# A change to a kernel

A Trainium2 kernel in raw Bass. Each change is traced through the code before it is run; then its result is given, and at the end why.

## The inputs

From the reference program:

~~~python
kernel_name = 'mk_gnn_ffn_d2_gnn_r32_990f7c'
~~~

The reference program's inputs, by name, type and shape:

~~~text
x: float32 [3125, 256]
src: int32 [53125]
dst: int32 [53125]
edge_weight: float32 [53125]
L0_gnn_W1: float32 [256, 1024]
L0_gnn_b1: float32 [1024]
L0_gnn_gamma: float32 [1024]
L0_gnn_beta: float32 [1024]
L0_gnn_W2: float32 [1024, 256]
L0_gnn_b2: float32 [256]
L0_ffn_router_w: float32 [8, 256]
L0_ffn_w1: float32 [8, 256, 256]
L0_ffn_b1: float32 [8, 256]
L0_ffn_w2: float32 [8, 256, 256]
L0_ffn_b2: float32 [8, 256]
L1_gnn_W: float32 [256, 512]
L1_gnn_b: float32 [256]
L1_ffn_gate_w: float32 [256, 16]
L1_ffn_gate_b: float32 [16]
L1_ffn_w1: float32 [16, 256, 512]
L1_ffn_b1: float32 [16, 512]
L1_ffn_w2: float32 [16, 512, 256]
L1_ffn_b2: float32 [16, 256]
L1_ffn_gamma: float32 [256]
L1_ffn_beta: float32 [256]
~~~

## The kernel

This version passes the check below. Parts that the changes do not touch are left out, as marked.

~~~python
import concourse.bass as bass
from concourse import mybir
from contextlib import ExitStack
fp32 = mybir.dt.float32
fp16 = mybir.dt.float16
i32 = mybir.dt.int32
u32 = mybir.dt.uint32
ALU = mybir.AluOpType
ACT = mybir.ActivationFunctionType
AX = mybir.AxisListType
ds = bass.ds
N = 3125
D = 256
NE = 53125
P = 125
T = N // P
DC = D // 128
# ... lines 18 to 21 left out
GROUP = 6
# ... lines 23 to 27 left out
REGION = -(-N // 128) * 128 + 128
# ... lines 29 to 37 left out
GROUP_TILES = 8
# ... lines 39 to 50 left out
def tail_tiles(experts):
    usual = 2 * N // 128 + experts // 2
    return min((4, 8), key=lambda tail: -(-(usual + 1 - tail) // GROUP_TILES) * GROUP_TILES + tail)
def moe_tiles(experts):
    most = (2 * N - experts) // 128 + experts
    tail = tail_tiles(experts)
    return -(-(most - tail) // GROUP_TILES) * GROUP_TILES + tail
def gnn_moe(nc, x, src, dst, edge_weight, L0_gnn_W1, L0_gnn_b1, L0_gnn_gamma, L0_gnn_beta, L0_gnn_W2,
# ... lines 59 to 63 left out
    MOST_TILES = max(moe_tiles(E0), moe_tiles(E1))
    ctx = ExitStack()
    with ctx:
# ... lines 67 to 86 left out
        xn16_dram = dram("xn16_dram", [N, 2 * D], fp16)
        xn_dram = dram("xn_dram", [N, D])
# ... lines 89 to 92 left out
        slots_in = dram("slots_in", [max(E0, E1) * REGION + 128, D + 2])
        y_dram = dram("y_dram", [2 * N + 128 * MOST_TILES, D])
# ... lines 95 to 98 left out
        arena = sb("arena", [128, 32768])
        work = sb("work", [128, 4104])
        def view(t, at, dims, parts=128, half=False):
            size = 1
            for d in dims:
                size *= d
            flat = t[0:parts, at:at + size // 2].bitcast(fp16) if half else t[0:parts, at:at + size]
            names = "abcd"[:len(dims)]
            if len(dims) == 1:
                return flat
            return flat.rearrange(f"p ({' '.join(names)}) -> p {' '.join(names)}",
                                  **{n: d for n, d in zip(names, dims)})
        h1T = view(arena, 0, [HC, N])
        ROWS = HC * N
# ... lines 113 to 139 left out
        before = sb("before", [P, P])
# ... lines 141 to 201 left out
        def chain(eng, s):
            n = [0]
            def link(ins):
                n[0] += 1
                ins.then_inc(s, 1)
                eng.wait_ge(s, n[0])
# ... lines 208 to 238 left out
        def _(sp):
# ... lines 240 to 243 left out
            for b in range(T // U):
                for p0, p1 in ((0, 112), (112, P)):
                    sp.dma_start(xres[p0:p1, b * U:(b + 1) * U, :], x_rows[p0:p1, b * U:(b + 1) * U, :]).then_inc(s_x[b], 16)
# ... lines 247 to 259 left out
            for b in range(T // U):
# ... lines 261 to 264 left out
                for p0, p1 in ((0, 112), (112, P)):
                    sp.dma_start(xn_rows[p0:p1, b * U:(b + 1) * U, :], x16[p0:p1, b * U:(b + 1) * U, 0:2 * D]).then_inc(s_xn, 16)
# ... lines 267 to 303 left out
        def _(pool):
# ... lines 305 to 330 left out
            pool.iota(region_row[:, :], [[REGION, 16]], base=0, channel_multiplier=0,
# ... lines 332 to 389 left out
        def _(dve):
# ... lines 391 to 419 left out
            dve.sem_inc(s_table, 1)
# ... lines 421 to 444 left out
            dve.sem_inc(s_ready, 1)
# ... lines 446 to 479 left out
        def first_graph_dense(s_evac):
# ... lines 481 to 483 left out
            GROUP = 3
            KG = KS // GROUP
            SLOTS = 4
# ... lines 487 to 515 left out
            def when_dense(eng, body):
                eng.wait_ge(s_ready, 1)
                n = eng.value_load(rounds[0:1, 1:2], min_val=0, max_val=1)
                with eng.If(n > 0):
                    body()
            @dense.sync
            def _(sp):
                def body():
                    for k in range(NG):
# ... lines 525 to 533 left out
                        at = sp.value_load(starts[0:1, GW[k]:GW[k] + 1], min_val=0, max_val=NE)
                        for to, frm in ((win_src, src_pad), (win_dst, dst_pad)):
                            sp.dma_start(to[:, k % 3, :], frm[ds(at, WIN)].rearrange("(p j) -> p j", j=KS)).then_inc(s_meta[k % 3], 16)
# ... lines 537 to 539 left out
            def _(pool):
                pool.wait_ge(s_xn, 32 * (T // U))
                def body():
                    nc.gpsimd.memset(rows16[:, 0:SLOTS * GROUP, 2 * D:2 * D + 1], 1.0).then_inc(s_one, 1)
                    for n in range(NG * KG):
# ... lines 545 to 549 left out
                        for i in range(GROUP):
                            slot = n % SLOTS * GROUP + i
                            nc.gpsimd.indirect_dma_start(
                                out=rows16[:, slot, 0:2 * D], out_offset=None, in_=xn16_dram[:, :],
                                in_offset=bass.IndirectOffsetOnAxis(ap=win_src[:, k % 3, GROUP * q + i:GROUP * q + i + 1], axis=0)).then_inc(s_row[slot], 16)
                when_dense(pool, body)
            @dense.vector
            def _(dve):
# ... lines 558 to 596 left out
                def statistics(g, m):
                    first, width = place(g)
                    dve.wait_ge(s_post, g * HC + m + 1)
                    nc.vector.bn_stats(bn6[:, m, g, :], h1T[:, m, first * P:first * P + width])
# ... lines 601 to 629 left out
            def _(pe):
                def gathered(n):
# ... lines 632 to 635 left out
                    for i in range(GROUP):
                        slot = n % SLOTS * GROUP + i
                        pe.wait_ge(s_row[slot], 16 * (n // SLOTS + 1))
                        mask = edge_masks[:, n % 2 * GROUP + i, :]
                        nc.tensor.matmul(psum[2][0:P, 0:D + 1], mask, rows16[:, slot, D:2 * D + 1], start=(q == 0 and i == 0), stop=False)
                        last = nc.tensor.matmul(psum[2][0:P, 0:D], mask, rows16[:, slot, 0:D], start=False, stop=(q == KG - 1 and i == GROUP - 1))
# ... lines 642 to 713 left out
            def _(act):
# ... lines 715 to 732 left out
                def biased(g, m):
                    n = g * HC + m
                    first, width = place(g)
                    act.wait_ge(s_proj, n + 1)
                    nc.scalar.activation(h1T[:, m, first * P:first * P + width], psum[4 + n % 2][:, 0:width], ACT.Identity,
# ... lines 738 to 756 left out
        def first_graph_general(s_evac, built):
            GROUP = 3
            KG = KS // GROUP
            RING = 3
# ... lines 761 to 768 left out
            def windows(eng, body, behind=None, ahead=None):
                n = eng.value_load(rounds[0:1, 2:3], min_val=0, max_val=ROUNDS)
                with eng.If(n > 0):
                    if ahead is not None:
                        ahead()
                    with eng.Fori(0, n) as r:
                        with eng.Fori(0, T // U) as b:
# ... lines 776 to 779 left out
            def _(sp):
                def body(r, b, rb):
                    for w in range(U):
                        sp.wait_ge(s_used, (rb * U + w + 1) * KG)
                        sp.sem_inc(s_went_sp, 1)
                        at = sp.value_load(starts[0:1, ds(b * U + w, 1)], min_val=0, max_val=NE)
                        at = sp.snap(at + r * WIN)
                        for to, frm in ((meta_src, src_pad), (meta_dst, dst_pad)):
                            sp.dma_start(to[:, w, :], frm[ds(at, WIN)].rearrange("(p j) -> p j", j=KS)).then_inc(s_meta[w], 16)
                windows(sp, body)
            @general.gpsimd
            def _(pool):
# ... lines 792 to 794 left out
                def body(r, b, rb):
                    for w in range(U):
                        x = rb * U + w
                        pool.wait_ge(s_meta[w], (rb + 1) * 32)
                        pool.sem_inc(s_went, 1)
                        for j in range(KS):
                            if j % GROUP == 0:
                                pool.wait_ge(s_used, FREE + (x - 1) * KG + j // GROUP + 1)
                                pool.sem_inc(s_went, 1)
# ... lines 804 to 806 left out
                windows(pool, body, ahead=one)
            @general.vector
            def _(dve):
                dve.sem_inc(s_sum, 1)
                dve.sem_inc(s_post, 1)
                def body(r, b, rb):
                    def masks(w, q):
                        x = rb * U + w
                        if q == 0:
                            dve.wait_ge(s_meta[w], (rb + 1) * 32)
                            nc.vector.tensor_scalar(dst_local[:, w, :], meta_dst[:, w, :], node_base[:, ds(b * U + w, 1)], None,
# ... lines 818 to 824 left out
                    def add(w):
# ... lines 826 to 831 left out
                        nc.vector.tensor_tensor(summed[:, w % 2, 0:D], acc[0:P, 0:D], tok[:, ds(b * U + w, 1), :],
                                                ALU.add).then_inc(s_sum, 1)
                        nc.vector.tensor_tensor(degree[:, ds(b * U + w, 1)], acc[0:P, D:D + 1], degree[:, ds(b * U + w, 1)],
                                                ALU.add).then_inc(s_sum, 1)
                    def bias(w):
                        g = rb * U + w
                        for q in range(2):
                            dve.wait_ge(s_proj, 2 * g + q + 1)
                            nc.vector.tensor_tensor(
                                h1T[:, 4 * q:4 * q + 4, ds((b * U + w) * P, P)],
# ... lines 842 to 857 left out
            def _(pe):
                pe.sem_inc(s_used, FREE)
                pe.sem_inc(s_t, 1)
# ... lines 861 to 897 left out
                windows(pe, body, ahead=one)
            @general.scalar
            def _(act):
                act.sem_inc(s_kept, 1)
                def body(r, b, rb):
                    for w in range(U):
                        g = rb * U + w
                        act.wait_ge(s_sum, 1 + (g + 1) * 2)
                        nc.scalar.copy(tok[:, ds(b * U + w, 1), :], summed[:, w % 2:w % 2 + 1, 0:D]).then_inc(s_kept, 1)
# ... lines 907 to 910 left out
        def second_graph_dense():
# ... lines 912 to 914 left out
            GROUP = 3
            KG = KS // GROUP
            RING = 6
# ... lines 918 to 920 left out
            SLOTS = ND * PARTS
# ... lines 922 to 951 left out
            def when_dense(eng, body):
                n = eng.value_load(rounds[0:1, 1:2], min_val=0, max_val=1)
                with eng.If(n > 0):
                    body()
            @dense.sync
            def _(sp):
                def body():
                    for k in range(NG):
                        if k >= 3:
                            sp.wait_ge(s_used, (k - 2) * KG)
                        at = sp.value_load(starts[0:1, GW[k]:GW[k] + 1], min_val=0, max_val=NE)
                        for to, frm in ((win_src, src_pad), (win_dst, dst_pad), (win_ew, ew_pad)):
                            sp.dma_start(to[:, k % 3, :], frm[ds(at, WIN)].rearrange("(p j) -> p j", j=KS)).then_inc(s_meta[k % 3], 16)
                when_dense(sp, body)
            @dense.gpsimd
            def _(pool):
                def body():
                    for n in range(NG * KG):
# ... lines 970 to 974 left out
                        for i in range(GROUP):
                            slot = n % RING * GROUP + i
                            nc.gpsimd.indirect_dma_start(
                                out=ring[:, slot, :], out_offset=None, in_=xn_dram[:, :],
                                in_offset=bass.IndirectOffsetOnAxis(ap=win_src[:, k % 3, GROUP * q + i:GROUP * q + i + 1], axis=0)).then_inc(s_row[slot], 16)
# ... lines 980 to 1028 left out
            def _(pe):
                def gathered(n):
# ... lines 1031 to 1034 left out
                    for i in range(GROUP):
                        slot = n % RING * GROUP + i
                        pe.wait_ge(s_row[slot], 16 * (n // RING + 1))
                        last = nc.tensor.matmul(psum[2][0:P, 0:D], edge_w[:, n % MASKS_AHEAD * GROUP + i, :], ring[:, slot, :],
# ... lines 1039 to 1090 left out
            def _(act):
# ... lines 1092 to 1119 left out
                def body():
# ... lines 1121 to 1123 left out
                    source = act.value_load(i_first[0:1, 0:1], min_val=0, max_val=N - 1)
                    act.dma_start(g_col[:, :], xn_dram[ds(source, 1), :].rearrange("a (c p) -> p (a c)", p=128),
# ... lines 1126 to 1139 left out
        def second_graph_general():
# ... lines 1141 to 1154 left out
            def windows(eng, body, ahead=None, behind=None):
                n = eng.value_load(rounds[0:1, 2:3], min_val=0, max_val=ROUNDS)
                with eng.If(n > 0):
                    if ahead is not None:
                        ahead()
                    with eng.Fori(0, n) as r:
                        with eng.Fori(0, T // U) as b:
# ... lines 1162 to 1166 left out
            def _(sp):
                def body(r, g, t, w, rb):
                    sp.wait_ge(s_used, FREE + (g - U + 1) * GROUPS)
                    sp.sem_inc(s_went_sp, 1)
                    sp.wait_ge(s_t, TURNED + g - U + 1)
                    sp.sem_inc(s_went_sp, 1)
                    at = sp.value_load(starts[0:1, ds(t, 1)], min_val=0, max_val=NE)
                    at = sp.snap(at + r * WIN)
                    for to, frm in ((meta_src, src_pad), (meta_dst, dst_pad), (meta_ew, ew_pad)):
                        sp.dma_start(to[:, w, :], frm[ds(at, WIN)].rearrange("(p j) -> p j", j=KS)).then_inc(s_meta[w], 16)
                    sp.dma_start(fbuf[:, w, :], xn_dram[ds(t * P, P), :]).then_inc(s_meta[w], 16)
                windows(sp, body)
            @general.gpsimd
            def _(pool):
                def body(r, g, t, w, rb):
                    pool.wait_ge(s_meta[w], (rb + 1) * META)
                    pool.sem_inc(s_went_pool, 1)
                    for j in range(KS):
                        if j % GROUP == 0:
                            pool.wait_ge(s_used, FREE + (g - 1) * GROUPS + j // GROUP + 1)
                            pool.sem_inc(s_went_pool, 1)
# ... lines 1188 to 1192 left out
            def _(dve):
# ... lines 1194 to 1196 left out
                dve.sem_inc(s_sum, 1)
                dve.sem_inc(s_relu, 1)
                def body(r, g, t, w, rb):
                    dve.wait_ge(s_meta[w], (rb + 1) * META)
                    nc.vector.tensor_scalar(dst_local[:, w, :], meta_dst[:, w, :], node_base[:, ds(t, 1)], None,
# ... lines 1202 to 1214 left out
                    nc.vector.tensor_tensor(summed[:, w % 2, 0:D], psum[w % 2][0:P, 0:D], tok[:, ds(t, 1), :],
                                            ALU.add).then_inc(s_sum, 1)
                    dve.wait_ge(s_sum, 1 + g + 1)
                    nc.vector.tensor_scalar(hm[:, w % 2, :], summed[:, w % 2, 0:D], rdegree[:, ds(t, 1)], None,
# ... lines 1219 to 1223 left out
                    nc.vector.scalar_tensor_tensor(x3[:, ds(t, 1), :], relu_in[:, w % 2:w % 2 + 1, :], 0.0,
                                                   xres[:, ds(t, 1), :], ALU.max, ALU.add).then_inc(s_x3, 1)
# ... lines 1226 to 1230 left out
            def _(pe):
                pe.sem_inc(s_used, FREE)
                pe.sem_inc(s_t, TURNED)
# ... lines 1234 to 1256 left out
            def _(act):
                def first_source():
                    source = act.value_load(i_first[0:1, 0:1], min_val=0, max_val=N - 1)
                    act.dma_start(g_col[:, :], xn_dram[ds(source, 1), :].rearrange("a (c p) -> p (a c)", p=128),
                                  allow_slow_non_contiguous=True).then_inc(s_first, 16)
                    act.wait_ge(s_first, 16)
                act.sem_inc(s_kept, 1)
                def body(r, g, t, w, rb):
                    act.wait_ge(s_sum, 1 + g + 1)
                    nc.scalar.copy(tok[:, ds(t, 1), :], summed[:, w % 2:w % 2 + 1, 0:D]).then_inc(s_kept, 1)
                    act.wait_ge(s_t, TURNED + g + 1)
                    nc.scalar.copy(hT[:, 0:DC, :], psum[2][:, 0:DC * P].rearrange("p (c n) -> p c n", c=DC))
                    for c in range(DC):
                        scaled = nc.scalar.activation(hT[:, DC + c, :], psum[2][:, (DC + c) * P:(DC + c + 1) * P], ACT.Copy,
                                                      scale=g_col[:, c:c + 1])
                    scaled.then_inc(s_ht, 1)
                windows(act, body, first_source)
            return general
        def dispatch(layer, E, F, w1, w2, softmax_first, s_tiles, s_weights, s_routed):
# ... lines 1276 to 1282 stand in the diff
            def span(b):
                return range(EDGE[b], EDGE[b + 1])
            w1s, w2s, early = expert_weights(layer, E, F)
            pools = [[work, 1600, 4096], [arena, 31400, 32768]] if first else [[arena, 26624, 32768]]
            def small(dims, parts=P, dt=fp32):
                size = 1
                for d in dims:
                    size *= d
                size += size % 2
                pool = next(p for p in pools if p[1] + size <= p[2])
                v = view(pool[0], pool[1], dims, parts)
                pool[1] += size
                return v if dt is fp32 else v.bitcast(dt)
            ysum = view(work, 0, [2, D], P)
# ... lines 1297 to 1303 left out
            nibble = small([NT], 1); word = small([NT // 4], 1); filled = small([1], 1)
            wts, pos_in, comb, tile_word, tile_row, pad_row = routing(E)
            def over(a, n=T, p=P):
                return a.unsqueeze(1).broadcast_to([p, n, E])
            s_w2 = sem("s_w2"); s_wl = sem("s_wl"); s_bn = sem("s_bn"); s_bns = sem("s_bns"); s_norm = sem("s_norm")
            s_y = sem("s_y"); s_ycopy = sem("s_ycopy"); s_x = sem("s_x"); s_xl = [sem(f"s_xl{b}") for b in range(B)] if first else []; s_st = sem("s_st"); s_var = sem("s_var")
            s_sq = sem("s_sq"); s_rs = sem("s_rs"); s_tok = sem("s_tok"); s_lt = sem("s_lt"); s_lc = sem("s_lc")
            s_lg = sem("s_lg"); s_lgr = sem("s_lgr"); s_both = sem("s_both"); s_rank = sem("s_rank"); s_rkr = sem("s_rkr")
            s_pos = sem("s_pos"); s_total = sem("s_total"); s_own = sem("s_own"); s_top = sem("s_top"); s_shift = sem("s_shift")
            s_ex = sem("s_ex"); s_sc = sem("s_sc"); s_pad = sem("s_pad"); s_padrow = sem("s_padrow"); s_cum = sem("s_cum"); s_zero = sem("s_zero")
            block = Programs()
            @block.sync
            def _(sp):
# ... lines 1317 to 1331 stand in the diff
                sp.wait_ge(s_wl, 16 * (E + early))
                if first:
                    for b in range(B):
                        sp.wait_ge(s_xl[b], 32)
                    sp.wait_ge(s_zero, 3)
                sp.wait_ge(s_padrow, 1)
                for e in range(E):
                    row = sp.value_load(pad_row[0:1, e:e + 1], min_val=e * REGION, max_val=e * REGION + N)
                    sp.dma_start(slots_in[ds(row, 128), :], zero_rows[:, :]).then_inc(s_pad, 16)
                sp.dma_start(slots_in[E * REGION:E * REGION + 128, :], zero_rows[:, :]).then_inc(s_pad, 16)
                sp.wait_ge(s_pad, 16 * (E + 1))
            @block.scalar
            def _(act):
                def batch_norm(b):
                    for m in range(HC):
                        part = h1T[:, m, EDGE[b] * P:EDGE[b + 1] * P]
                        nc.scalar.activation(part, part, ACT.Relu, bias=bn_shift[:, m:m + 1],
                                             scale=bn_scale[:, m:m + 1]).then_inc(s_norm, 1)
                if first:
                    act.dma_start(b2g_bc, L0_gnn_b2.partition_broadcast(128)).then_inc(s_w2, 16)
                    act.wait_ge(s_bn, HC)
                    nc.scalar.activation(bn_shift[:, :], bnmv[:, :, 1], ACT.Sqrt, bias=eps[:, :]).then_inc(s_bns, 1)
                    act.wait_ge(s_bn, HC + 4)
                    batch_norm(0)
                    batch_norm(1)
                def roots(b):
                    act.wait_ge(s_var, EDGE[b + 1])
                    nc.scalar.activation(mean_v[:, EDGE[b]:EDGE[b + 1]], mv[:, EDGE[b]:EDGE[b + 1], 1], ACT.Sqrt,
# ... lines 1360 to 1366 left out
                if first:
# ... lines 1368 to 1383 left out
            def _(pool):
                if first:
# ... lines 1386 to 1389 left out
                for t in range(T):
                    if t in EDGE:
                        pool.wait_ge(s_pos, batch_of[t] + 1)
                    for k in range(2):
                        nc.gpsimd.indirect_dma_start(
                            out=slots_in[:, :], out_offset=bass.IndirectOffsetOnAxis(ap=pos_in[:, t, k:k + 1], axis=0),
                            in_=tok_t[:, t, :], in_offset=None).then_inc(s_sc, 16)
                pool.wait_ge(s_sc, 16 * 2 * T)
                pool.sem_inc(s_routed, 1)
            @block.tensor
            def _(pe):
                def product(t):
                    if t >= 2:
                        pe.wait_ge(s_ycopy, t - 1)
                    for m in range(HC):
                        if t in EDGE:
# ... lines 1406 to 1408 left out
                    last.then_inc(s_y, 1)
                def logits(t):
                    b = batch_of[t]
                    pe.wait_ge(s_lc, t + 1)
                    if t in EDGE and b >= 2:
                        pe.wait_ge(s_lgr, b - 1)
                    for c in range(DC):
                        last = nc.tensor.matmul(psum[4 + b % 2][0:P, (t - EDGE[b]) * E:(t - EDGE[b] + 1) * E], tT[:, t % 4, c, :],
                                                gateT[layer][:, c, :], start=(c == 0), stop=(c == DC - 1))
                    last.then_inc(s_lg, 1)
                def transposes_and_logits(b):
                    for t in span(b):
# ... lines 1421 to 1427 left out
                        if t not in EDGE:
                            logits(t - 1)
                    logits(EDGE[b + 1] - 1)
                def ranks(b):
                    pe.wait_ge(s_cum, EDGE[b + 1])
# ... lines 1433 to 1435 left out
                    nc.tensor.matmul(to, before[:, :], both[:, EDGE[b]:EDGE[b + 1], :].rearrange("p t e -> p (t e)"), start=True, stop=False)
                    last = nc.tensor.matmul(to, ones[0:P, 0:P], cum[:, EDGE[b]:EDGE[b + 1], :].rearrange("p t e -> p (t e)"), start=False, stop=True)
                    last.then_inc(s_rank, 1)
                if first:
                    pe.wait_ge(s_w2, 32)
                if first:
# ... lines 1442 to 1462 left out
            def _(dve):
                link = chain(dve, s_own)
                def residual(t):
                    if first:
                        if t in EDGE:
                            dve.wait_ge(s_xl[batch_of[t]], 32)
                        dve.wait_ge(s_y, t + 1)
# ... lines 1470 to 1479 left out
                def normalise(b):
                    dve.wait_ge(s_sq, b + 1)
                    nc.vector.reciprocal(rstd[:, EDGE[b]:EDGE[b + 1]], mean_v[:, EDGE[b]:EDGE[b + 1]]).then_inc(s_rs, 1)
# ... lines 1483 to 1486 left out
                def choose(b):
                    r, n_b = slice(EDGE[b], EDGE[b + 1]), len(span(b))
                    dve.wait_ge(s_lg, EDGE[b + 1])
                    pt = psum[4 + b % 2][0:P, 0:n_b * E].rearrange("p (t e) -> p t e", e=E)
                    if first:
# ... lines 1492 to 1497 left out
                    for n, t in enumerate(span(b)):
                        dve.wait_ge(s_top, 2 * EDGE[b] + n + 1)
                        nc.vector.max_index(i8[:, t, :], v8[:, t, :], lg[:, t, :]).then_inc(s_top, 1)
                    dve.wait_ge(s_top, 2 * EDGE[b + 1])
# ... lines 1502 to 1510 left out
                def places(b):
                    r, n_b = slice(EDGE[b], EDGE[b + 1]), len(span(b))
# ... lines 1513 to 1520 left out
                if first:
# ... lines 1522 to 1530 left out
                    dve.wait_ge(s_w2, 32)
                link(nc.vector.memset(cum[:, 0, :], 0.0))
                if first:
# ... lines 1534 to 1601 left out
                link(nc.vector.scalar_tensor_tensor(tcount, tcount, -float(E * REGION), valid, ALU.add, ALU.mult))
                link(nc.vector.tensor_scalar(tile_row[:, 0:NT], tcount, float(E * REGION), None, ALU.add))
                dve.sem_inc(s_tiles, 1)
# ... lines 1605 to 1616 left out
                dve.sem_inc(s_weights, 1)
            return block
        def experts_stage(layer, E, F, w1, w2, act_fn, s_tiles, s_weights, s_routed, s_result, s_sum, s_v):
            NT = moe_tiles(E)
            FC = F // 128
            eb = EB0 if layer == 0 else EB1
            w1s, w2s, early = expert_weights(layer, E, F)
            _, _, _, tile_word, tile_row, _ = routing(E)
            G = GROUP_TILES
            TAIL = tail_tiles(E)
            S = 4
            LEAST = -(-(-(-2 * N // 128) - TAIL) // G)
            assert G % S == 0 and TAIL % S == 0
            xin = view(work, 0, [S, D + 2])
            xT = view(work, S * (D + 2), [S, D])
# ... lines 1632 to 1635 left out
            assert AHEAD < LEAST and AHEAD * (G // 2) * ROWS_EACH >= T
# ... lines 1637 to 1640 left out
            s_xi = [sem(f"s_xi_{w}") for w in range(S)]
# ... lines 1642 to 1644 left out
            s_gb = sem("s_gb"); s_te = sem("s_te"); s_ix = sem("s_ix"); s_pay = sem("s_pay"); s_spare = sem("s_spare"); s_table = sem("s_table"); s_w2l = sem("s_w2l"); s_went = sem("s_went"); s_stored = sem("s_stored")
            block = Programs()
            def groups(eng, body, engine=None, ahead=0):
                def step(i, count, more):
                    experts = []
                    if engine is not None:
                        _, words = nc.values_load_multi_w_load_instructions(
                            tile_word[0:1, ds(i * (G // 4), count // 4)], engines=(engine,), min_val=0, max_val=(1 << 16) - 1)
                        experts = [eng.snap((words[w // 4] >> 4 * (w % 4)) & (E - 1)) for w in range(count)]
                    body(i, experts, count, more)
                n = eng.value_load(tile_groups[0:1, 0:1], min_val=LEAST, max_val=(NT - TAIL) // G)
                for i in range(ahead):
                    step(i, G, True)
# ... lines 1658 to 1672 stand in the diff
                for e in range(early, E):
                    sp.dma_start(w2s[:, e * FC * D:(e + 1) * FC * D].rearrange("p (c d) -> p c d", c=FC),
                                 w2[e].rearrange("(c p) d -> p c d", p=128)).then_inc(s_w2l, 16)
                if layer == 0:
                    sp.dma_start(wraw, L1_gnn_W.rearrange("(o p) i -> p o i", p=128)).then_inc(s_v, 16)
                def body(i, experts, count, more):
                    for w in range(count):
                        if more or w + S < count:
                            sp.wait_ge(s_xt, i * G + w + 1)
# ... lines 1682 to 1688 stand in the diff
                if layer == 1:
                    sp.wait_ge(s_gb, 16)
            @block.tensor
            def _(pe):
                def x_transposes(i, w):
                    pe.wait_ge(s_xi[w % S], (i * (G // S) + w // S + 1) * 16)
                    for c in range(DC):
                        at = (w % 2) * D + c * 128
                        last = nc.tensor.transpose(psum[4 + w % S // 2][:, at:at + 128], xin[:, w % S, c * 128:(c + 1) * 128], ident[:, :])
                    last.then_inc(s_xt, 1)
                pe.wait_ge(s_tiles, 1)
                nc.tensor.matmul(psum[7][:, 0:NT], ones[0:1, 0:128], tile_e[:, 0:NT], start=True, stop=True).then_inc(s_te, 1)
# ... lines 1701 to 1709 stand in the diff
                        for c in range(DC):
                            last = nc.tensor.matmul(psum[w % S][:, 0:F], xT[:, w % S, c * 128:(c + 1) * 128],
                                                    w1s[:, ds(experts[w] * (DC * F) + c * F, F)], start=(c == 0), stop=(c == DC - 1))
                        last.then_inc(s_h, 1)
                    def hidden_transposes(w):
                        pe.wait_ge(s_hc, i * G + w + 1)
                        for c in range(FC):
                            last = nc.tensor.transpose(psum[w % S][:, c * 128:(c + 1) * 128], hN[:, w % 2, c * 128:(c + 1) * 128], ident[:, :])
                        last.then_inc(s_g, 1)
                    def second_product(w):
                        pe.wait_ge(s_gc, S + i * G + w + 1)
                        pe.wait_ge(s_oc, i * (G // 2) + w // 2 + 1)
                        for c in range(FC):
                            last = nc.tensor.matmul(psum[6 + w % S // 2][:, (w % 2) * D:(w % 2) * D + D],
                                                    hTt[:, w % 2, c * 128:(c + 1) * 128],
                                                    w2s[:, ds(experts[w] * (FC * D) + c * D, D)], start=(c == 0), stop=(c == FC - 1))
# ... lines 1726 to 1728 left out
                    hidden_transposes(0)
                    for w in range(count):
                        if w + 2 < count:
                            first_product(w + 2)
                        if w + 1 < count:
                            hidden_transposes(w + 1)
                        if w == 0:
                            if early < E:
                                pe.wait_ge(s_w2l, 16 * (E - early))
                            pe.wait_ge(s_te, 2)
                        second_product(w)
                        if w % 2 == 0 and (more or w + S < count):
                            x_transposes(i, w + S)
# ... lines 1742 to 1753 stand in the diff
                        act.wait_ge(s_g, 2 + i * G + w + 1)
                        act.wait_ge(s_o2, i * G + w + 1)
                        for c in range(FC):
                            last = nc.scalar.activation(hTt[:, w % 2, c * 128:(c + 1) * 128], psum[w % S][:, c * 128:(c + 1) * 128], act_fn,
                                                        bias=vecs[:, ds(experts[w] * FC + (eb + c), 1)])
                        last.then_inc(s_gc, 1)
                groups(act, body, mybir.EngineType.Activation)
            @block.vector
            def _(dve):
                dve.sem_inc(s_oc, 2)
                dve.wait_ge(s_te, 1)
                nc.vector.tensor_copy(expert_of[:, 0:NT], psum[7][:, 0:NT]).then_inc(s_te, 1)
                dve.wait_ge(s_te, 2)
                dve.wait_ge(s_spare, 1)
                def xT_copy(i, w):
                    dve.wait_ge(s_xt, i * G + w + 2)
                    dve.wait_ge(s_h, i * G + w + 2)
                    nc.vector.tensor_copy(xT[:, w % S:w % S + 2, :],
                                          psum[4 + w % S // 2][:, :].rearrange("p (w d) -> p w d", w=2)).then_inc(s_xc, 1)
                    dve.wait_ge(s_stored, i * (G // 2) + w // 2 + 1)
                    pair = slice(w % S, w % S + 2)
                    nc.vector.tensor_tensor(second[:, w // 2 % 2, :], xin[:, pair, D + 1], expert_of[:, ds(i * G + w, 2)], ALU.is_equal).then_inc(s_pay, 1)
                    nc.vector.tensor_tensor(first_row[:, w // 2 % 2, :], xin[:, pair, D], spare_row[:, ds(i * G + w, 2)], ALU.min).then_inc(s_pay, 1)
                    dve.wait_ge(s_pay, i * G + w + 2)
                    last = nc.vector.tensor_tensor(y_row[:, w % G:w % G + 2], first_row[:, w // 2 % 2, :], second[:, w // 2 % 2, :], ALU.add)
                    last.then_inc(s_ix, 1)
                for w in range(0, S, 2):
                    xT_copy(0, w)
                def body(i, experts, count, more):
                    def hidden_copy(w):
                        dve.wait_ge(s_h, S + i * G + w + 1)
                        dve.wait_ge(s_g, i * G + w + 1)
                        nc.vector.tensor_copy(hN[:, w % 2, 0:F], psum[w % S][:, 0:F]).then_inc(s_hc, 1)
                    def result_copy(q):
                        dve.wait_ge(s_o2, 2 + i * G + 2 * q + 2)
                        dve.wait_ge(s_stored, 2 + i * (G // 2) + q + 1)
# ... lines 1790 to 1792 left out
                    for w in range(count):
# ... lines 1794 to 1797 left out
                        elif more or w + S < count:
                            xT_copy(i, w + S)
                groups(dve, body)
            @block.gpsimd
            def _(pool):
                pool.iota(spare_row, [[128, MOST_TILES]], base=2 * N, channel_multiplier=1,
                          allow_small_or_imprecise_dtypes=True).then_inc(s_spare, 1)
                pool.sem_inc(s_stored, 4)
# ... lines 1806 to 1811 left out
                def body(i, experts, count, more):
                    for q in range(count // 2):
                        pool.wait_ge(s_oc, 2 + i * (G // 2) + q + 1)
                        pool.sem_inc(s_went, 1)
                        for w in range(2):
                            nc.gpsimd.indirect_dma_start(
                                out=y_dram[:, :], out_offset=bass.IndirectOffsetOnAxis(ap=y_row[:, 2 * q + w:2 * q + w + 1], axis=0),
                                in_=y_out[:, q % 2, w, :], in_offset=None).then_inc(s_yo[q % 2], 16)
                        if isinstance(i, int) and i < AHEAD:
                            for t in range(ROWS_EACH * (i * (G // 2) + q), min(T, ROWS_EACH * (i * (G // 2) + q + 1))):
                                more_rows(t)
                        if q:
                            pool.wait_ge(s_yo[(q - 1) % 2], (i * (G // 4) + (q - 1) // 2 + 1) * 32)
                            pool.sem_inc(s_stored, 1)
                    pool.wait_ge(s_yo[1], (i * (G // 4) + count // 4) * 32)
                    pool.sem_inc(s_stored, 1)
                groups(pool, body, ahead=AHEAD)
                pool.sem_inc(s_result, 1)
            return block
# ... lines 1831 to 1837 stand in the diff
            combT = view(work, D, [2, 4 * P], 16)
            shift_v = view(work, D + 8 * P, [T], P)
            wts, _, comb, _, _, _ = routing(E)
            total = xres if first else tok
            def on_pool(t):
                return t % 4 < 3 if first else t % 2 == 0
            def pool_sums(t):
                return sum(on_pool(n) for n in range(t + 1))
            def dve_sums(t):
                return t + 1 - pool_sums(t)
            s_b2 = sem("s_b2"); s_gam = sem("s_gam"); s_y = [sem(f"s_y{n}") for n in range(len(LOAD) - 1)]
            s_ct = sem("s_ct"); s_cc = sem("s_cc"); s_bb = sem("s_bb"); s_scaled = sem("s_scaled"); s_one = sem("s_one")
            s_two = sem("s_two"); s_psum = sem("s_psum"); s_dsum = sem("s_dsum")
            s_st = sem("s_st"); s_var = sem("s_var"); s_sq = sem("s_sq"); s_rs = sem("s_rs"); s_shift = sem("s_shift")
            s_norm = sem("s_norm"); s_gain = sem("s_gain"); s_n = sem("s_n"); s_io = sem("s_io")
            s_vt = sem("s_vt"); s_vd = sem("s_vd"); s_wt = sem("s_wt")
# ... lines 1854 to 1867 stand in the diff
                    for p0, p1 in ((0, 112), (112, P)):
                        sp.dma_start(to[p0:p1, BATCH[b]:BATCH[b + 1], :], tok[p0:p1, BATCH[b]:BATCH[b + 1], :]).then_inc(s_io, 16)
                sp.wait_ge(s_io, 32 * B)
            @block.tensor
            def _(pe):
                def comb_transposes(g):
                    if g >= 2:
                        pe.wait_ge(s_cc, g - 1)
                    for t in range(4 * g, min(4 * g + 4, T)):
                        last = nc.tensor.transpose(psum[g % 2][0:E, (t % 4) * P:(t % 4 + 1) * P], comb[:, t, :], ident[0:P, 0:P])
                    last.then_inc(s_ct, 1)
                pe.wait_ge(s_weights, 1)
                comb_transposes(0)
                comb_transposes(1)
                if first:
# ... lines 1883 to 1899 left out
            def _(act):
                act.dma_start(b2e, b2).then_inc(s_b2, 16)
                if not first:
                    act.wait_ge(s_sum, T)
                    act.dma_start(fgam_bc, L1_ffn_gamma.partition_broadcast(128)).then_inc(s_gam, 16)
                if first:
                    act.dma_start(gb_bc, L1_gnn_b.partition_broadcast(128)).then_inc(s_v, 16)
                    act.wait_ge(s_v, 32)
                def comb_copy(g):
                    n = min(4, T - 4 * g)
                    act.wait_ge(s_ct, g + 1)
                    if g >= 2:
                        act.wait_ge(s_bb, 4 * (g - 1))
                    nc.scalar.copy(combT[0:E, g % 2, 0:n * P], psum[g % 2][0:E, 0:n * P]).then_inc(s_cc, 1)
                def roots(b):
                    act.wait_ge(s_var, BATCH[b + 1])
                    nc.scalar.activation(mean_v[:, BATCH[b]:BATCH[b + 1]], mv[:, BATCH[b]:BATCH[b + 1], 1], ACT.Sqrt,
                                         bias=eps[0:P, :]).then_inc(s_sq, 1)
                def normalise(t):
                    if t in BATCH:
# ... lines 1920 to 1925 stand in the diff
                for t in range(T):
                    loaded(act, t)
                    nc.scalar.activation(y_in[:, t, 0, :], y_in[:, t, 0, :], ACT.Copy, scale=wts[:, t, 0:1]).then_inc(s_scaled, 1)
                    if t % 4 == 3 and 4 * (t // 4 + 2) < T:
                        comb_copy(t // 4 + 2)
                    if t - 3 in BATCH[1:]:
                        roots(BATCH.index(t - 3) - 1)
                    if any(done < BATCH[b + 1] <= t - 5 for b in range(B)):
                        normalise(done)
                        done += 1
                for b in range(B):
                    if BATCH[b + 1] + 3 >= T:
                        roots(b)
# ... lines 1939 to 1942 left out
            def _(pool):
                def first_rows(t):
                    pool.wait_ge(s_scaled, t + 1)
                    pool.tensor_tensor(total[:, t, :], total[:, t, :], y_in[:, t, 0, :], ALU.add).then_inc(s_one, 1)
                def second_rows(t):
                    if on_pool(t):
                        pool.wait_ge(s_one, t + 1)
                        pool.wait_ge(s_two, t + 1)
                        pool.tensor_tensor(total[:, t, :], total[:, t, :], y_in[:, t, 1, :], ALU.add).then_inc(s_psum, 1)
# ... lines 1952 to 1957 left out
                for t in range(T):
# ... lines 1959 to 1961 left out
                    if not first and t >= BEHIND:
                        residual(t - BEHIND)
                if not first:
# ... lines 1965 to 1967 left out
            def _(dve):
                def second_scaled(t):
                    loaded(dve, t)
                    dve.wait_ge(s_bb, t + 1)
                    nc.vector.scalar_tensor_tensor(y_in[:, t, 1, :], y_in[:, t, 1, :], wts[:, t, 1:2], psum[2 + t % 4][0:P, 0:D],
                                                   ALU.mult, ALU.add).then_inc(s_two, 1)
                def second_rows(t):
                    if not on_pool(t):
                        dve.wait_ge(s_one, t + 1)
                        dve.wait_ge(s_two, t + 1)
                        nc.vector.tensor_tensor(total[:, t, :], total[:, t, :], y_in[:, t, 1, :], ALU.add).then_inc(s_dsum, 1)
# ... lines 1979 to 1998 left out
                if first:
# ... lines 2000 to 2007 left out
                for t in range(T + 3):
# ... lines 2009 to 2018 left out
                    if not first and t >= BEHIND:
                        gain(gained)
                        gained += 1
                for b in range(B):
                    if BATCH[b + 1] + 4 >= T + 3:
                        scales(b)
                    while not first and gained < BATCH[b + 1]:
                        gain(gained)
                        gained += 1
            return block
        wts_all = sb("wts", [P, T, 2]); pos_in_all = sb("pos_in", [P, T, 2], i32)
        tile_word_all = sb("tile_word", [1, MOST_TILES // 4], i32); tile_row_all = sb("tile_row", [1, MOST_TILES], i32)
        tile_groups = sb("tile_groups", [1, 1], i32)
        pad_row_all = sb("pad_row", [1, 16], i32)
        tile_e = sb("tile_e", [1, MOST_TILES])
        y_row = sb("y_row", [128, GROUP_TILES], i32)
        def routing(E):
            return (wts_all, pos_in_all, comb_all[0:P, 0:T * E].rearrange("p (t e) -> p t e", e=E),
# ... lines 2037 to 2043 stand in the diff
            s_sum = sem("s_sum"); s_v = sem("s_v")
            route = dispatch(layer, E, F, w1, w2, softmax_first, s_tiles, s_weights, s_routed)
            part[0] += 1
            apply = experts_stage(layer, E, F, w1, w2, act_fn, s_tiles, s_weights, s_routed, s_result, s_sum, s_v)
            part[0] += 1
            add_up = combine(layer, E, moe_tiles(E), b2, s_weights, s_result, s_sum, s_v)
            with nc.Block() as block:
                @block.sync
                def _(sp):
                    route.on_sync(sp)
                    apply.on_sync(sp)
                    add_up.on_sync(sp)
                @block.scalar
# ... lines 2057 to 2075 left out
        def message_pass(ahead, dense, general):
            with nc.Block() as block:
                @block.sync
                def _(sp):
                    if ahead is not None:
                        ahead.on_sync(sp)
# ... lines 2082 to 2084 left out
                def _(act):
                    if ahead is not None:
                        ahead.on_scalar(act)
# ... lines 2088 to 2090 left out
                def _(pool):
                    if ahead is not None:
                        ahead.on_gpsimd(pool)
# ... lines 2094 to 2096 left out
                def _(pe):
                    if ahead is not None:
                        ahead.on_tensor(pe)
# ... lines 2100 to 2102 left out
                def _(dve):
                    if ahead is not None:
                        ahead.on_vector(dve)
# ... lines 2106 to 2126 left out
def kernel(**inputs):
# ... lines 2128 to 2137 left out
    args.append(nc.dram_tensor("out_0_dram", (N, D), _mybir.dt.float32, kind="ExternalOutput").ap())
# ... lines 2139 to 2141 left out
~~~

## The check

Each version is built for the chip and then run in the instruction-level simulator with its race detector on. The run must end, and the outputs must be finite and agree with the reference within bounds. A version can fail by a data race, a semaphore race, a deadlock, NaN or inf, wrong values, a read of memory that it has not written, or a refusal by the build. The simulator fills memory that was never written with NaN and refuses most reads of bytes that still belong to an earlier tile.

## Change 1, to the kernel above

~~~diff
--- before.py
+++ after.py
@@ -1276,7 +1276,7 @@
             NT = moe_tiles(E)
             FC = F // 128
             first = layer == 0
-            EDGE = (0, 4, 8, 12, 16, 19, 22, 24, T) if first else (0, 2, 6, 11, 16, 21, T)
+            EDGE = (*range(0, T, 2), T) if first else (0, 2, 6, 11, 16, 21, T)
             B = len(EDGE) - 1
             batch_of = [next(b for b in range(B) if t < EDGE[b + 1]) for t in range(T)]
             MOST = max(EDGE[b + 1] - EDGE[b] for b in range(B))
@@ -1317,15 +1317,13 @@
                 if first:
                     sp.dma_start(w2g, L0_gnn_W2.rearrange("(m p) d -> p m d", p=128)).then_inc(s_w2, 16)
                     x_rows = x.rearrange("(t p) d -> p t d", p=P)
+                    sp.wait_ge(s_w2, 32)
                     for b in range(B):
                         for p0, p1 in ((0, 112), (112, P)):
                             sp.dma_start(xres[p0:p1, EDGE[b]:EDGE[b + 1], :], x_rows[p0:p1, EDGE[b]:EDGE[b + 1], :]).then_inc(s_xl[b], 16)
-                    sp.wait_ge(s_w2, 32)
                 for e in range(E):
                     sp.dma_start(w1s[:, e * DC * F:(e + 1) * DC * F].rearrange("p (c f) -> p c f", c=DC),
                                  w1[e].rearrange("(c p) f -> p c f", p=128)).then_inc(s_wl, 16)
-                if first:
-                    sp.wait_ge(s_y, T)
                 for e in range(early):
                     sp.dma_start(w2s[:, e * FC * D:(e + 1) * FC * D].rearrange("p (c d) -> p c d", c=FC),
                                  w2[e].rearrange("(c p) d -> p c d", p=128)).then_inc(s_wl, 16)
@@ -1658,15 +1656,15 @@
                 with eng.Fori(ahead, n) as i:
                     step(i, G, True)
                 step(n, TAIL, False)
+            def load(eng, n, slot):
+                row = eng.value_load(tile_row[0:1, ds(n, 1)], min_val=0, max_val=E * REGION)
+                eng.dma_start(xin[:, slot, :], slots_in[ds(row, 128), :]).then_inc(s_xi[slot], 16)
             @block.sync
             def _(sp):
                 sp.wait_ge(s_tiles, 1)
                 sp.wait_ge(s_routed, 1)
-                def load(n, slot):
-                    row = sp.value_load(tile_row[0:1, ds(n, 1)], min_val=0, max_val=E * REGION)
-                    sp.dma_start(xin[:, slot, :], slots_in[ds(row, 128), :]).then_inc(s_xi[slot], 16)
-                for w in range(S):
-                    load(w, w)
+                for w in range(0, S, 2):
+                    load(sp, w, w)
                 if layer == 1:
                     sp.dma_start(fbet_bc, L1_ffn_beta.partition_broadcast(128)).then_inc(s_gb, 16)
                     sp.wait_ge(s_weights, 1)
@@ -1682,7 +1680,7 @@
                             sp.sem_inc(s_went, 1)
                             sp.wait_ge(s_ix, i * (G // 2) + w // 2 + 1)
                             sp.sem_inc(s_went, 1)
-                            load(i * G + w + S, w % S)
+                            load(sp, i * G + w + S, w % S)
                 groups(sp, body)
                 if early < E:
                     sp.wait_ge(s_w2l, 16 * (E - early))
@@ -1701,9 +1699,10 @@
                 pe.sem_inc(s_h, S)
                 pe.sem_inc(s_g, 2)
                 pe.sem_inc(s_o2, 2)
-                for w in range(S):
-                    x_transposes(0, w)
                 def body(i, experts, count, more):
+                    if isinstance(i, int) and i == 0:
+                        for w in range(S):
+                            x_transposes(0, w)
                     def first_product(w):
                         pe.wait_ge(s_xc, i * (G // 2) + w // 2 + 1)
                         pe.wait_ge(s_gc, i * G + w + 1)
@@ -1742,12 +1741,15 @@
                             x_transposes(i, w + S + 1)
                     if not more:
                         pe.wait_ge(s_oc, 2 + i * (G // 2) + count // 2)
-                groups(pe, body, mybir.EngineType.PE)
+                groups(pe, body, mybir.EngineType.PE, ahead=1)
             @block.scalar
             def _(act):
                 nc.scalar.activation(scal[:, 0:1], eps[0:1, :], act_fn).then_inc(s_table, 1)
                 act.wait_ge(s_table, 1)
                 act.wait_ge(s_tiles, 1)
+                act.wait_ge(s_routed, 1)
+                for w in range(1, S, 2):
+                    load(act, w, w)
                 act.sem_inc(s_gc, S)
                 def body(i, experts, count, more):
                     for w in range(count):
@@ -1831,7 +1833,7 @@
         def combine(layer, E, NT, b2, s_weights, s_result, s_sum, s_v):
             BATCH = [0, 3, 6, 9, 12, 15, 18, 21, 23, T]
             B = len(BATCH) - 1
-            LOAD = [0, 2, 6, 12, 18, 23, T]
+            LOAD = [*range(0, T, 2), T]
             first = layer == 0
             y_in = view(arena, 0, [T, 2, D], P)
             b2e = view(work, 0, [D], E)
@@ -1854,14 +1856,16 @@
             def loaded(eng, t):
                 if t in LOAD:
                     eng.wait_ge(s_y[LOAD.index(t)], 32)
+            def y_loads(eng, start):
+                y_rows = y_dram[0:2 * N, :].rearrange("(t p k) d -> p t k d", p=P, k=2)
+                for b in range(start, len(LOAD) - 1, 2):
+                    for p0, p1 in ((0, 112), (112, P)):
+                        eng.dma_start(y_in[p0:p1, LOAD[b]:LOAD[b + 1], :, :], y_rows[p0:p1, LOAD[b]:LOAD[b + 1], :, :]).then_inc(s_y[b], 16)
             block = Programs()
             @block.sync
             def _(sp):
                 sp.wait_ge(s_result, 1)
-                y_rows = y_dram[0:2 * N, :].rearrange("(t p k) d -> p t k d", p=P, k=2)
-                for b in range(len(LOAD) - 1):
-                    for p0, p1 in ((0, 112), (112, P)):
-                        sp.dma_start(y_in[p0:p1, LOAD[b]:LOAD[b + 1], :, :], y_rows[p0:p1, LOAD[b]:LOAD[b + 1], :, :]).then_inc(s_y[b], 16)
+                y_loads(sp, 0)
                 to = (xn_dram if first else out).rearrange("(t p) d -> p t d", p=P)
                 for b in range(B):
                     sp.wait_ge(s_n, BATCH[b + 1])
@@ -1920,6 +1924,8 @@
                         act.wait_ge(s_shift, BATCH.index(t) + 1)
                     nc.scalar.activation(tok[:, t, :], total[:, t, :], ACT.Identity, scale=rstd[:, t:t + 1],
                                          bias=shift_v[:, t:t + 1]).then_inc(s_n if first else s_norm, 1)
+                act.wait_ge(s_result, 1)
+                y_loads(act, 1)
                 comb_copy(0)
                 comb_copy(1)
                 done = 0
@@ -2037,7 +2043,7 @@
                     tile_word_all, tile_row_all, pad_row_all)
         def expert_weights(layer, E, F):
             if layer == 0:
-                return view(arena, 27304, [E * DC * F]), view(arena, 0, [E * (F // 128) * D]), E
+                return view(arena, 27304, [E * DC * F]), view(arena, 0, [E * (F // 128) * D]), 0
             return view(arena, 0, [E * DC * F]), view(arena, E * DC * F, [E * (F // 128) * D]), 10
         def moe(layer, E, F, w1, w2, b2, softmax_first, act_fn):
             s_tiles = sem("s_tiles"); s_weights = sem("s_weights"); s_routed = sem("s_routed"); s_result = sem("s_result")
~~~

### Trace

1. The diff, in order.
 - `EDGE` in layer 0 becomes 0, 2, …, 24, 25. B goes from 8 to 13 and the largest batch from 4 to 2. It touches `s_xl`, the `psum[4 + b % 2]` parity and every `t in EDGE` wait.
 - In dispatch sync, `sp.wait_ge(s_w2, 32)` moves ahead of the x loads, and `sp.wait_ge(s_y, T)` goes.
 - `load` takes an engine. SP primes `xin` slots 0 and 2, touching `s_xi`, `tile_row` and `slots_in`.
 - SP's refill call becomes `load(sp, …)`.
 - PE's first four `x_transposes` move into `body` at trip 0, and `ahead=1`.
 - ACT waits on `s_routed` and primes slots 1 and 3.
 - `LOAD` becomes 0, 2, …, 24, 25: 13 batches, 13 `s_y`.
 - `y_loads` is split, even batches on SP and odd ones on ACT after `s_result`.
 - Layer 0 `early` goes from E to 0.

2. `EDGE`. `range(0, 25, 2)` ends in 24, so the tuple ends 24, 25 and the last batch has one tile. The old tuple also ended in (24, T), so a one-tile batch is an existing shape.
 - First trips: b=0 is tiles 0–1 in `psum[4]`; b=1 is tiles 2–3 in `psum[5]`.
 - For b=2, t=4, `pe.wait_ge(s_lgr, 1)` waits for the evacuation of batch 0.
 - Middle: b=6 holds tiles 12–13 and waits for 5. Last: b=12 is tile 24 and waits for 11.
 - Pool waits `s_pos` at `batch_of[t] + 1`, 13 at t=24.
 - SP loads two pieces per batch, so each `s_xl[b]` reaches 32, as the waits ask.
 The PE, ACT and DVE batch schedules are partly left out. The printed counts agree with 13 batches.

3. Semaphore budget: 5 more `s_xl` in layer 0 and 7 more `s_y` in each combine. The allocator `sem` is left out, so the total cannot be formed.

4. `s_w2` moved earlier. Can it form a cycle? The 32 is 16 from SP's `w2g`, issued just before, and 16 from `act.dma_start(b2g_bc, …)`, which ACT issues before its first printed wait in the `first` branch. Nothing there needs the x loads. No cycle.

5. `s_y` wait removed, `early` 0. The wait guarded `w2s` at arena 0, which lies over `h1T` (arena 0 to 25000, as HC·N). With `early` 0, `for e in range(early)` is empty and `sp.wait_ge(s_wl, 16 * E)` matches E loads of `w1s`, which starts at 27304, beyond `h1T`. `w2s` is now loaded in the expert stage, after `sp.wait_ge(s_routed, 1)`. That follows every scatter, every `s_pos`, every logit and thus every product reading `h1T`. E loads raise `s_w2l` to 16·E, and PE waits `16 * (E - early)` at w == 0 before `second_product(0)`. This closes.

6. PE with `ahead=1`. `step(0, 8, True)` runs with an integer 0, then `Fori(1, n)`. The minimum of n is `LEAST`, and the assertion `AHEAD < LEAST` leaves room for one. The four transposes need `s_xi[0..3] >= 16`. They precede the first product, which waits for `s_xc` from DVE, itself fed by `s_xt`. Order preserved, no cycle.

7. `s_xi` with two engines. Slots 1 and 3 get their first 16 from ACT and later ones from SP. SP's refill of slot 1 waits `s_xt >= 2`, and PE's second transpose waited `s_xi[1] >= 16`. So ACT's increment is complete before SP's begins, and no wait mixes the two. ACT's `value_load` of `tile_row` follows `s_tiles`. The semaphore side holds.

8. What does ACT's load read, and who wrote it? It reads `slots_in[ds(row, 128), :]`. There are two writers.
 - Pool's scatters, all complete before `pool.sem_inc(s_routed, 1)`.
 - SP's padding: `sp.dma_start(slots_in[ds(row, 128), :], zero_rows[:, :]).then_inc(s_pad, 16)` for each expert, then the extra block at `E * REGION`.
 Padding completion is waited on only by `sp.wait_ge(s_pad, 16 * (E + 1))`, on SP. Formerly all four priming loads followed that wait on SP itself.

9. Does `s_routed` or `s_tiles` carry the padding to ACT? Pool's printed path to `s_routed` is `s_pos`, the scatters, then `s_sc >= 16 * 2 * T`; `s_pad` does not occur. `s_tiles` is a `dve.sem_inc` after the tile rows; its printed neighbours name no `s_pad`. SP raises no printed semaphore after its `s_pad` wait that ACT awaits. SP's padding also follows `s_padrow` and the weight loads, so it may come late. The Trainium skill's DMA page states that DMAs are not ordered by engine or queue, and that a reader must wait on the earlier DMA's completion semaphore; ACT does not wait on `s_pad`.

10. Do the bytes meet? Padding for an expert begins in its region at `pad_row` and covers 128 rows, the rest of its last partial tile. ACT reads tiles 1 and 3. In layer 1, `early` is 10, `E - 1` is used as a mask and `pad_row` holds 16, so E is 16. 6250 assignments give about 391 per expert.
 - With 391 rows, expert 0 has tiles 0–2 full and tile 3 holds rows 384–511; padding starts at 391. ACT's load of slot 3 reads 391–511 while SP may still be writing them.
 - With 129–255 rows, tile 1 is the partial one.
 - With 257–384, tile 2 ends expert 0, SP loads it, and slots 1 and 3 may both be full tiles.
 The overlap therefore depends on the routing, but both layers run the same code and the likely counts include it.

11. Combine. `LOAD` has 13 batches; SP takes 0, 2, …, 12 and ACT 1, 3, …, 11. Each `s_y[b]` has one issuer and two pieces, 32. ACT's `y_in` writes follow `s_result`, raised by Pool after all stores, which follow `s_oc`, hence the last products that read the weights under `y_in`. ACT waiting there delays `comb_copy`, on which no expert-stage instruction depends. Closes.

12. Weighing: the weight move, the split semaphores and the smaller batches hold on the printed lines. The fault met first is in the expert stage: ACT's priming reads of `slots_in` are ordered with the scatters but not with SP's zero padding. The forecast is a data race on DRAM, subject to the drawn routing putting a partial tile in slot 1 or 3 and to no ordering in the left-out lines.

Verdict before the run: it fails with a data race (chance of passing: 34 in 100).

### Result

The version failed with a data race.

~~~text
RaceCondition: Single-core race (core 0)
READ(slots_in) without proper synchronization with prior op WRITE(slots_in) that updates s_pad_3_0 to 32, but this READ only waited on s_pad_3_0 >= 0 since its last clear or decrement (55 increments before that are not counted). Both are SDMA packets (numbered per (queue, engine) ring, over the whole run, in the order their producers registered them): prior is packets on HWDGE queue of SP (qSPDynamicHW) engines 0,1,2,3,4,5,6,7,8,9,10,11,12,13,14,15 (#265 on engine 0); current is packets on HWDGE queue of Activation (qActDynamicHW) engines 0,1,2,3,4,5,6,7,8,9,10,11,12,13,14,15 (#33 on engine 0) [cut]
Prior Instruction I-17305 :  SP DMACopy out=[dt.float32@slots_in_set:R[SP_tmp_17303][[258, 128], [1, 258]], R64[SP_bcreg1_lo:SP_bcreg1_hi]] in=[dt.float32@zero_rows_set:[[258, 128], [1, 258]], R64[SP_bcreg1_lo:SP_bcreg1_hi]] queue=qSPDynamicHW mode=Copy oob_is_err=True cce_op=AluOpType.bypass single_packet=False ant_dge_precooked=True  update:S[s_pad_3_0]+=16
Current Instruction I-17917 : ACT DMACopy out=[dt.float32@work_set+258:[[4104, 128], [1, 258]], R64[Activation_bcreg0_lo:Activation_bcreg0_hi]] in=[dt.float32@slots_in_set:R[Activation_tmp_17915][[258, 128], [1, 258]], R64[Activation_bcreg0_lo:Activation_bcreg0_hi]] queue=qActDynamicHW mode=Copy oob_is_err=True cce_op=AluOpType.bypass single_packet=False ant_dge_precooked=True  update:S[s_xi_1_3_1]+=16
~~~

## Trying a fix

Step 9 found this fault. The earlier write, SP's `zero_rows` copy, takes `s_pad` to 32, expert 1's padding. The later read is ACT's load for slot 1, updating `s_xi_1_3_1`; it waited for `s_pad` only at 0. ACT needs SP's order after `s_pad`. The message is cut.

~~~diff
--- before.py
+++ after.py
@@ -1638,4 +1638,5 @@
             first_row = view(st6_all, 2 * MOST_TILES + 4, [2, 2])
             s_xi = [sem(f"s_xi_{w}") for w in range(S)]
+            s_padded = sem("s_padded")
             s_yo = [sem(f"s_yo_{q}") for q in range(2)]
             s_xt = sem("s_xt"); s_xc = sem("s_xc"); s_h = sem("s_h"); s_hc = sem("s_hc")
@@ -1664,4 +1665,5 @@
                 sp.wait_ge(s_tiles, 1)
                 sp.wait_ge(s_routed, 1)
+                sp.sem_inc(s_padded, 1)
                 for w in range(0, S, 2):
                     load(sp, w, w)
@@ -1749,4 +1751,5 @@
                 act.wait_ge(s_tiles, 1)
                 act.wait_ge(s_routed, 1)
+                act.wait_ge(s_padded, 1)
                 for w in range(1, S, 2):
                     load(act, w, w)
~~~

SP raises `s_padded` after its own waits on `s_pad` and `s_routed`, so both ACT loads inherit all padding and SP's other waits. SP needs nothing from ACT's later program to get there, so no cycle appears. One semaphore per layer is added to an allocator that is left out. A second fault behind the first, likely around the split `y_in` loads or the 13 batches in left-out lines, remains the larger risk. Chance of passing: 71 in 100.

The patched version passed the check.

The run confirms that the race is gone and no later fault shows in the simulator; the patched version was not run on a chip. The patch cures the fault: the data and both issuing engines stay. ACT's first loads now cannot go out before SP is past its own wait on `s_routed`, so ACT's separate wait on it adds no order. The forecast's fear of a second fault around `y_in` or the batches did not come true.

## Why change 1 failed

The deciding rule is in the Trainium skill's DMA page: the same engine or queue does not order a DMA after another whose bytes it reads; a wait on the earlier DMA's completion semaphore does. Before the change SP issued all four priming loads itself, after its wait on the padding, so program order on SP protected them. On a chip the load can take stale padding rows, whose last two columns feed `y_row`.

The trace in hindsight. Steps 8 and 9 decided it, and they hold. Step 10 tried expert 0's padding against tiles 1 and 3; the message names slot 1 and the second padding completion, likely expert 1's, so the exact rows differ from its examples. Its "likely counts include it" was a guess about the routing; the run settles that a pair met. Steps 2, 3 and 9 leaned on left-out lines: the batch schedules, the semaphore total and what precedes `s_tiles`. The patched version keeps the new `EDGE`, `LOAD`, `early` and split loads, and adds a semaphore in each layer; the doubt of step 2 closes in the simulator, and the failing version, which was built and run, had already answered those of steps 3 and 9. Step 9's sentence that SP raises no printed semaphore after its `s_pad` wait that ACT awaits holds only up to ACT's priming loads: in `combine` ACT later waits on even batches of `s_y`, and in layer 0 on `s_v`, which SP's DMAs raise. Those waits come too late to order the loads.

To carry over. When DMA loads move to another issuing engine, list every earlier write of the bytes they read and check that the new engine is ordered after each one's completion, including those the old engine had waited for itself. The new engine may wait on the completion semaphore itself or, as in the patch, on a semaphore that another engine raises after such a wait.
